# A change to a kernel

A Trainium2 kernel in raw Bass. Each change is traced through the code before it is run; then its result is given, and at the end why.

## The inputs

From the reference program:

~~~python
kernel_name = 'mk_xattn_ffn_d2_seqx_r4_3a98b7'
~~~

The reference program's inputs, by name, type and shape:

~~~text
x: float32 [4, 512, 512]
ctx_2048: float32 [4, 512, 512]
mask_BxS2_bk0: bool [4, 512]
L0_ffn_gate_w: float32 [1408, 512]
L0_ffn_up_w: float32 [1408, 512]
L0_ffn_down_w: float32 [512, 1408]
L0_ffn_gate_s: float32 [1408]
L0_ffn_up_s: float32 [1408]
L0_ffn_down_s: float32 [512]
L1_ffn_w_gate: float32 [2048, 512]
L1_ffn_w_up: float32 [2048, 512]
L1_ffn_w_down: float32 [512, 2048]
~~~

## The kernel

This version passes the check below. Parts that the changes do not touch are left out, as marked.

~~~python
import concourse.bass as bass
from concourse import mybir
from contextlib import ExitStack
T, D, B, S2 = 2048, 512, 4, 512
I0, I1 = 1408, 2048
P = 128
NT = T // P
TPB = NT // B
KD = D // P
C0, C1 = I0 // P, I1 // P
PAIRS = NT // 2
FP8_MAX, ACT_FLOOR, W_FLOOR = 448.0, 1e-4, 1e-6
Q_EPS, LN_EPS = 1e-5, 1e-5
HALF_OFFSET = 1536.0
ROUND_HALF = 2.0 ** 23 + 0x6600
ROUND_E4M3 = 1.5 * 2.0 ** 20
E4M3_LEAST = 2.0 ** -6
EXPONENT = 0x7F800000
MASKED = -1e30
ISQ_D, ISQ_I1 = float(D) ** -0.5, float(I1) ** -0.5
SM_SCALE = float(D) ** -0.5
def fused_blocks(nc, x, ctx_t, ctx_n, mask, gate_t, up_t, down_t, gate_s, up_s, down_s,
# ... lines 23 to 25 left out
    ALU = mybir.AluOpType
    ACT = mybir.ActivationFunctionType
    AX = mybir.AxisListType
    RMAX, RADD = bass.bass_isa.ReduceOp.max, bass.bass_isa.ReduceOp.add
    with ExitStack() as ctx:
        def sb(name, shape, dt=fp32):
            return ctx.enter_context(nc.sbuf_tensor(name, shape, dt))
        def sem(name):
            return ctx.enter_context(nc.semaphore(name))
        X = sb("X", [P, NT, D])
        H512 = sb("H512", [P, KD, D], fp16)
        H128 = sb("H128", [P, P])
        I32 = sb("I32", [P, P])
        I16 = sb("I16", [P, P], fp16)
        mhalf = sb("mhalf", [P, 1])
# ... lines 41 to 46 left out
        us = sb("us", [P, C0])
        ds_bc = sb("ds_bc", [P, D])
        one_bf = sb("one_bf", [1, P], bf16)
        one_f = sb("one_f", [1, P])
        mbias = sb("mbias", [1, B * S2], bf16)
        vrow = sb("vrow", [1, B])
        valid = sb("valid", [P, B])
# ... lines 54 to 57 left out
        thr = sb("thr", [P, 3])
        nthr = sb("nthr", [P, 3])
        cmx = sb("cmx", [P, B, 16])
        cmxa = sb("cmxa", [P, B, 16])
        cinv = sb("cinv", [P, B, 16])
        csd = sb("csd", [P, B, 16])
        KB = 256
        arena = sb("arena", [P, 161 * KB])
        def cut(kb, words, dt=fp32):
            a = arena[:, int(kb * KB):int(kb * KB) + words]
            return a if dt == fp32 else a.bitcast(dt)
# ... lines 69 to 72 left out
        ds_row = cut(158, 512)[0:1, :]
        ctxT = cut(96, 4096).rearrange("p (e k m) -> p e k m", e=2, k=KD)
        wdq = cut(112, 4096).rearrange("p (e k m) -> p e k m", e=2, k=KD)
# ... lines 76 to 103 left out
        HA = [cut(82 + 8 * u, 2048) for u in range(2)]
        HB = cut(98, 2048)
        HC = [cut(106 + 8 * u, 2048) for u in range(2)]
        hT = cut(122, 2048).rearrange("p (c m) -> p c m", c=C1)
        Y = cut(130, 2048)
        yr = cut(138, 2048)
        yrh = yr.bitcast(fp16).rearrange("p (c m t) -> p c m t", m=P, t=2)
        HD = cut(16, 2048)
# ... lines 112 to 123 left out
        ps = ctx.enter_context(nc.psum_tensor("ps", [P, 8, 512], fp32))
        def bank(i):
            return ps[:, i, :]
        def bank4(i):
            return ps[:, i, :].rearrange("p (k m) -> p k m", k=4)
        x_in = [sem(f"x_in{e}") for e in range(B)]
        x0_in = [sem("x_in_tile0"), sem("x_in_tile1")]
        cT0_in = [sem(f"cT_in0_{b}") for b in range(KD)]
        cT_in, const_in, row_in, had_in = [sem(f"cT_in{e}") for e in range(B)], sem("const_in"), sem("row_in"), sem("had_in")
        c_round, c_pround = sem("c_round"), sem("c_pool_round")
        gu_in, dn_in = sem("gate_up_in"), sem("down_in")
        w1a_in = [sem("w1a_in0"), sem("w1a_in1")]
        w1a_done = sem("w1a_done")
        w1_in = [sem("w1_in0"), sem("w1_in1")]
        w1_mark, w1_done = sem("w1_mark"), sem("w1_done")
        prep, ones_r, mask_r, wdq0_r, wdq_r, eye16 = (
            sem(n) for n in ("prep", "ones_ready", "mask_ready", "wdq0_ready", "wdq_ready", "eye16"))
        ds_ps, ds_r, valid_ps, valid_r = sem("ds_ps"), sem("ds_ready"), sem("valid_ps"), sem("valid_ready")
        c_amax0, c_amax, c_all, c_small, c_scaled, c_grid = (
            sem("c_" + n) for n in ("amax0", "amax", "all", "small", "scaled", "grid"))
        st_step, st_rstd = {}, {}
        for g in "abcd":
            st_step[g], st_rstd[g] = sem(g + "_stat"), sem(g + "_rstd")
# ... lines 147 to 152 left out
            sem("c_" + n) for n in ("xn_ready", "transposed", "xT_ready", "scores", "neg_max", "probs", "probs_transposed", "pT_ready", "readout", "norm", "added"))
# ... lines 154 to 159 left out
        x_v = x.rearrange("(t p) d -> p t d", p=P)
        out_v = out.rearrange("(t p) d -> p t d", p=P)
        def tile_of(t, j):
            return t[:, bass.ds(j, 1), :].rearrange("p a d -> p (a d)")
        def wait(eng, s, v):
            if not isinstance(v, int) or v > 0:
                eng.wait_ge(s, v)
        def tiles(eng, body, lead, lag, start=None):
            first = lag + 2 + lag % 2
            end = NT - lead - (NT - lead) % 2
            for k in range(-lead if start is None else start, first):
                body(k, k % 2)
            with eng.Fori(first // 2, end // 2) as pair:
                for u in range(2):
                    body(2 * pair + u, u)
            for k in range(end, NT + lag):
                body(k, k % 2)
        def blocks(t, e):
            return t[:, e, :, :].rearrange("p k (n m) -> p (k n) m", m=P)
        def spread(t, e):
            return t[:, e, :].unsqueeze(2).to_broadcast([P, 16, P])
        def on(j):
            return not isinstance(j, int) or 0 <= j < NT
        block = ctx.enter_context(nc.Block())
        w1_src = [w.rearrange("(k p) i -> p k i", p=P) for w in (wg_t, wu_t)] + [wd_t.rearrange("(c p) n -> p c n", p=P)]
        def w1_chunk(n):
            if n < 8:
                return w1_src[n // 4][:, n % 4, :]
            return w1_src[2][:, 4 * (n - 8):4 * (n - 8) + 4, :]
        @block.sync
        def _(sp):
            for dst, src in ((I32[:, :], eye), (mhalf[:, :], half)):
                sp.dma_start(dst, src).then_inc(const_in, 16)
            def ctx_load(e):
                if e >= 2:
                    sp.wait_ge(wdq0_r if e == 2 else wdq_r, KD if e == 2 else e - 2)
                sp.dma_start(ctxT[:, e % 2, :, :], ctx_t[e].rearrange("(k p) m -> p k m", p=P)).then_inc(cT_in[e], 16)
            def x_load(e):
                sp.dma_start(X[:, TPB * e:TPB * e + TPB, :], x_v[:, TPB * e:TPB * e + TPB, :]).then_inc(x_in[e], 16)
            for t in range(2):
                sp.dma_start(X[:, t, :], x_v[:, t, :]).then_inc(x0_in[t], 16)
            sp.dma_start(ctxT[:, 0, 3, :], ctx_t[0][3 * P:4 * P, :]).then_inc(cT0_in[3], 16)
            sp.dma_start(X[:, 2:4, :], x_v[:, 2:4, :]).then_inc(x_in[0], 16)
            for dst, src in ((gs[:, :], gate_s), (us[:, :], up_s), (ds_row[:, :], down_s), (cut(156, 512).bitcast(i32)[0:1, :], mask)):
                sp.dma_start(dst, src).then_inc(row_in, 16)
            sp.wait_ge(gu_in, 32)
            ctx_load(1)
            x_load(1)
            for dst, src in ((H128[:, :], had128), (H512[:, :, :], had512.rearrange("(k p) m -> p k m", p=P))):
                sp.dma_start(dst, src).then_inc(had_in, 16)
            x_load(2)
            x_load(3)
            def w1a_load(k):
                if k >= 2:
                    sp.wait_ge(w1a_done, 3 * (k - 1))
                for i in range(2):
                    sp.dma_start(w1a[k % 2][:, i, :], w1_src[i][:, k // 4, D * (k % 4):D * (k % 4) + D]).then_inc(w1a_in[k % 2], 16)
                sp.dma_start(w1a[k % 2][:, 2, :], w1_src[2][:, k, :]).then_inc(w1a_in[k % 2], 16)
            for k in range(NT):
                if k == 2:
                    ctx_load(2)
                elif k == 8:
                    ctx_load(3)
                w1a_load(k)
            sp.wait_ge(mask_r, 2)
            sp.wait_ge(ds_ps, 1)
            sp.wait_ge(a_add, NT)
            for e in range(B):
                if e:
                    sp.wait_ge(ctx2_in, 32 * e)
                for t, src in enumerate((ctx_t, ctx_n)):
                    sp.dma_start(ctxs[:, B - 1 - e, t, :, :], src[e].rearrange("(k p) m -> p k m", p=P)).then_inc(ctx2_in, 16)
            sp.wait_ge(w1a_done, 3 * NT)
            sp.wait_ge(b_add, NT)
            for n in range(12):
                if n >= 2:
                    sp.wait_ge(w1_done, n - 1)
                sp.dma_start(w1raw[n % 2], w1_chunk(n)).then_inc(w1_in[n % 2], 16)
            for j in range(NT):
                sp.wait_ge(d_add, j + 1)
                sp.dma_start(out_v[:, j, :], X[:, j, :]).then_inc(out_done, 16)
            sp.wait_ge(out_done, 16 * NT)
        @block.gpsimd
        def _(pool):
            def root(g, j, u):
                r = room[g]
                pool.wait_ge(st_step[g], 4 * j + 4)
                nc.gpsimd.tensor_tensor(rstd[r][:, u, :], ve[r][:, u, :], mhalf[:, :], ALU.pow).then_inc(st_rstd[g], 1)
            def maxima(e):
                if e == 0:
                    pool.wait_ge(c_amax0, KD)
                else:
                    pool.wait_ge(c_amax, e)
                nc.gpsimd.partition_all_reduce(cmxa[:, e, :], cmx[:, e, :], P, RMAX).then_inc(c_all, 1)
            def context_add(e, b):
                pool.wait_ge(c_grid, 8 * e + 2 * b + 2)
                nc.gpsimd.tensor_tensor(wdq[:, e % 2, b, :], wdq[:, e % 2, b, :], ctxT[:, e % 2, b, :], ALU.add).then_inc(c_pround, 1)
            def context_subtract(e, b):
                pool.wait_ge(c_pround, 8 * (e - 1) + b + 1)
                nc.gpsimd.tensor_tensor(wdq[:, e % 2, b, :], wdq[:, e % 2, b, :], ctxT[:, e % 2, b, :], ALU.subtract).then_inc(c_pround, 1)
            def context_back(e, b):
                pool.wait_ge(c_pround, 8 * (e - 1) + 4 + b + 1)
                part = wdq[:, e % 2, b, :].rearrange("p (n m) -> p n m", m=P)
                last = nc.gpsimd.tensor_tensor(part, part, spread(csd, e)[:, 4 * b:4 * b + 4, :], ALU.mult)
                if b == KD - 1:
                    last.then_inc(wdq_r, 1)
            pool.wait_ge(const_in, 32)
            root("a", 0, 0)
            root("a", 1, 1)
            maxima(0)
            for dst, src, done in ((gW, gate_t.rearrange("(k p) i -> p k i", p=P), gu_in),
                                   (uW, up_t.rearrange("(k p) i -> p k i", p=P), gu_in),
                                   (dW, down_t.rearrange("(c p) n -> p c n", p=P), dn_in)):
                pool.dma_start(dst, src).then_inc(done, 16)
            root("a", 2, 0)
            root("b", 0, 0)
            root("b", 1, 1)
            for g in range(PAIRS - 1):
                n0, n1, e = 2 * g + 2, 2 * g + 3, g // 2 + 1
                ahead = g % 2 == 0 and e < B
                root("a", n1, 1)
                if ahead:
                    maxima(e)
                    context_add(e, 0)
                    context_add(e, 1)
                root("b", n0, 0)
                if ahead:
                    context_add(e, 2)
                    context_add(e, 3)
                    for b in range(3):
                        context_subtract(e, b)
                root("b", n1, 1)
                if n0 + 2 < NT:
                    root("a", n0 + 2, 0)
                if ahead:
                    context_subtract(e, 3)
                    for b in range(KD):
                        context_back(e, b)
            pool.wait_ge(prep, 1)
            nc.gpsimd.partition_all_reduce(wtot[:, :], wsum[:, :], P, RADD).then_inc(prep, 1)
            tiles(pool, lambda k, u: on(k) and root("c", k, u), 0, 0)
            def pool_stages(j, u):
                pool.wait_ge(d_bf0, 2 * j + 2)
                for s, (src, dst) in enumerate(((HB, HA[u]), (HA[u], HD), (HD, HC[u]))):
                    if s:
                        pool.wait_ge(d_bfp, 6 * j + 2 * s)
                    else:
                        wait(pool, d_bfp, 6 * j)
                    if s == 2:
                        wait(pool, d_htp, 4 * j - 4)
# ... lines 310 to 312 left out
            def d_body(k, u):
                if on(k + 2):
                    root("d", k + 2, u)
                if on(k - 1):
                    pool_stages(k - 1, 1 - u)
            tiles(pool, d_body, 2, 1)
        def half_bank(i):
            return ps[:, i, :].bitcast(fp16).rearrange("p (c m) -> p c m", c=8)
        qT_bank = ps[:, 4, 0:256].bitcast(fp16).rearrange("p (k m) -> p k m", k=KD)
        @block.scalar
        def _(act):
            def context_scaled(e, b):
                act.wait_ge(c_small, 2 * e + 2)
                if b == 0:
                    wait(act, a_mm, 4 * e - 4)
                for n in range(4):
                    last = nc.scalar.activation(wdq[:, e % 2, b, n * P:n * P + P], ctxT[:, e % 2, b, n * P:n * P + P], ACT.Copy,
                                                scale=cinv[:, e, 4 * b + n:4 * b + n + 1])
                last.then_inc(c_scaled, 1)
            def first_context_back(b):
                act.wait_ge(c_round, 2 * b + 2)
                for n in range(4):
                    last = nc.scalar.activation(wdq[:, 0, b, n * P:n * P + P], wdq[:, 0, b, n * P:n * P + P], ACT.Copy,
                                                scale=csd[:, 0, 4 * b + n:4 * b + n + 1])
                last.then_inc(wdq0_r, 1)
            def a_scale(j):
                u = j % 2
                act.wait_ge(a_smalls, 3 * j + 3)
                wait(act, a_round, 4 * j - 4)
                for b in range(KD):
                    nc.scalar.activation(a_v[u][:, b * P:b * P + P], a_xn[u][:, b * P:b * P + P], ACT.Copy,
                                         scale=a_sm[:, u, 2, b:b + 1]).then_inc(a_v_r, 1)
            def a_back(j):
                u = j % 2
                act.wait_ge(a_round, 4 * j + 4)
                wait(act, a_tp, j - 1)
                for b in range(KD):
                    nc.scalar.activation(a_xdq[u][:, b * P:b * P + P], a_q[u][:, b * P:b * P + P], ACT.Copy,
                                         scale=a_sm[:, u, 1, b:b + 1]).then_inc(a_xdq_r, 1)
            def a_evac(j):
                act.wait_ge(a_tp, j + 1)
                wait(act, a_mm, j - 1)
                nc.scalar.activation(a_xT[j % 2], bank4(4), ACT.Copy).then_inc(a_xT_r, 1)
# ... lines 356 to 362 left out
            def b_evac(j):
                at = j % 4 * P
                act.wait_ge(b_tp, j + 1)
                wait(act, b_gu, C0 * (j // 2 - 1))
                nc.scalar.activation(xhT[:, :, at:at + P], bank4(2 + j % 2), ACT.Copy).then_inc(b_xh_r, 1)
            def b_silu(g, c):
                n = C0 * g + c
                act.wait_ge(b_gu, n + 1)
                wait(act, b_h_r, n - 1)
                nc.scalar.activation(b_sil[n % 2], bank(n % 2)[:, 0:2 * P], ACT.Silu, scale=gs[:, c:c + 1]).then_inc(b_sil_r, 1)
            def b_high(g, c):
                n, at = C0 * g + c, g % 2 * 2 * P
                act.wait_ge(b_h_r, n + 1)
                if c == 0:
                    wait(act, b_dn, 2 * g - 2)
                nc.scalar.activation(hh[:, c, at:at + 2 * P], b_h[n % 2], ACT.Copy).then_inc(b_hh_r, 1)
            def b_group(g):
                n0, n1, more = 2 * g + 2, 2 * g + 3, g + 1 < PAIRS
                e = g // 2 + 1
                ahead = g % 2 == 0 and e < B
                sums = (0, 0, 3, 5, 8, 10, 13, 16)
                for c in range(C0):
                    b_silu(g, c)
                    if c >= 1:
                        b_high(g, c - 1)
                    if more:
                        if c == 2:
                            a_back(n0)
                        if c == 4:
                            a_evac(n0)
                            a_scale(n1)
                        if c == 7:
                            a_back(n1)
                        if c == 8:
                            a_evac(n1)
                        if ahead and c in (5, 6):
                            context_scaled(e, 2 * c - 10)
                            context_scaled(e, 2 * c - 9)
                        if c in (0, 6, 9):
                            k = sums[g] + (0, 6, 9).index(c)
                            if k < sums[g + 1]:
                                weight_sums(k)
                    elif c == 6:
                        act.wait_ge(valid_ps, 1)
                        nc.scalar.activation(valid[:, :], bank(2)[:, 0:B], ACT.Copy).then_inc(valid_r, 1)
                b_high(g, C0 - 1)
                if more:
                    if n0 + 2 < NT:
                        a_scale(n0 + 2)
                    b_evac(n0)
                    b_evac(n1)
            for b in range(KD - 1):
                act.dma_start(ctxT[:, 0, b, :], ctx_t[0][b * P:b * P + P, :]).then_inc(cT0_in[b], 16)
            context_scaled(0, 0)
            context_scaled(0, 1)
# ... lines 418 to 437 left out
            def c_body(k, u):
                w = 1 - u
                if on(k + 1):
                    act.wait_ge(c_tp, k + 2)
                    wait(act, c_sc, k)
                    nc.scalar.activation(c_xT[w], bank4(w), ACT.Copy).then_inc(c_xT_r, 1)
                if on(k - 1):
                    act.wait_ge(c_ptp, k)
                    wait(act, c_ro, k - 2)
                    nc.scalar.activation(c_pT[w], bank4(4 + w), ACT.Copy).then_inc(c_pT_r, 1)
                if on(k):
                    act.wait_ge(c_neg, 2 * k + 2)
                    wait(act, c_ptp, k - 1)
                    wait(act, c_norm, 2 * k - 2)
                    nc.scalar.activation(c_p[u], bank(2 + u), ACT.Exp, bias=c_sm[:, u, 1:2], scale=SM_SCALE,
                                         accum_out=c_sm[:, u, 2:3]).then_inc(c_p_r, 1)
            tiles(act, c_body, 1, 1)
            def d_silu(k, u, n):
                i = 4 * k + n
                act.wait_ge(d_gu, i + 1)
                wait(act, d_h_r, i - 1)
                nc.scalar.activation(d_sil[n % 2], bank(2 * (n % 2)), ACT.Silu, scale=f_sm[:, u, 4:5]).then_inc(d_sil_r, 1)
# ... lines 460 to 520 left out
        def _(dve):
            V = nc.vector
# ... lines 523 to 532 left out
            def norm(g, j, u, dst, ready):
                r = room[g]
                dve.wait_ge(st_rstd[g], j + 1)
                V.tensor_scalar(dst, tile_of(X, j), mv[r][:, u, 0:1], rstd[r][:, u, :], ALU.subtract, ALU.mult).then_inc(ready, 1)
            def first_context_max(b):
                dve.wait_ge(cT0_in[b], 16)
                V.tensor_reduce(cmx[:, 0, 4 * b:4 * b + 4], ctxT[:, 0, b, :].rearrange("p (n m) -> p n m", m=P), AX.X, ALU.max,
                                apply_absolute_value=True).then_inc(c_amax0, 1)
            def context_max(e):
                dve.wait_ge(cT_in[e], 16)
                V.tensor_reduce(cmx[:, e, :], blocks(ctxT, e % 2), AX.X, ALU.max, apply_absolute_value=True).then_inc(c_amax, 1)
            def context_scales(e):
                dve.wait_ge(c_all, e + 1)
                V.tensor_scalar(csd[:, e, :], cmxa[:, e, :], W_FLOOR, 1.0 / FP8_MAX, ALU.max, ALU.mult).then_inc(c_small, 1)
                dve.wait_ge(c_small, 2 * e + 1)
                V.reciprocal(cinv[:, e, :], csd[:, e, :]).then_inc(c_small, 1)
            def context_grid(e, b):
                w, grid = wdq[:, e % 2, b, :], ctxT[:, e % 2, b, :]
                dve.wait_ge(c_scaled, 4 * e + b + 1)
                V.tensor_scalar(grid.bitcast(i32), w.bitcast(i32), EXPONENT, None, ALU.bitwise_and).then_inc(c_grid, 1)
                dve.wait_ge(c_grid, 8 * e + 2 * b + 1)
                V.tensor_scalar(grid, grid, E4M3_LEAST, ROUND_E4M3, ALU.max, ALU.mult).then_inc(c_grid, 1)
            def first_context_rounding(b):
                w, grid = wdq[:, 0, b, :], ctxT[:, 0, b, :]
                dve.wait_ge(c_grid, 2 * b + 2)
                V.tensor_tensor(w, w, grid, ALU.add).then_inc(c_round, 1)
                dve.wait_ge(c_round, 2 * b + 1)
                V.tensor_tensor(w, w, grid, ALU.subtract).then_inc(c_round, 1)
            def a_stats(j):
                if j < 2:
                    dve.wait_ge(x0_in[j], 16)
                else:
                    dve.wait_ge(x_in[j // 4], 16)
                stats("a", j, j % 2)
            def a_norm(j):
                u = j % 2
                wait(dve, a_v_r, 4 * j - 4)
                wait(dve, a_xdq_r, 4 * j - 4)
                norm("a", j, u, a_xn[u], a_xn_r)
                n = 3 * j
                a, back, to8 = (a_sm[:, u, i, :] for i in range(3))
                dve.wait_ge(a_xn_r, j + 1)
                V.tensor_reduce(a, a_xn[u].rearrange("p (b m) -> p b m", m=P), AX.X, ALU.max,
                                apply_absolute_value=True).then_inc(a_smalls, 1)
                dve.wait_ge(a_smalls, n + 1)
                V.tensor_scalar(back, a, ACT_FLOOR, 1.0 / FP8_MAX, ALU.max, ALU.mult).then_inc(a_smalls, 1)
                dve.wait_ge(a_smalls, n + 2)
                V.reciprocal(to8, back).then_inc(a_smalls, 1)
            def a_rounding(j):
                u, n = j % 2, 4 * j
                dve.wait_ge(a_v_r, 4 * j + 4)
                wait(dve, a_round, n)
                V.tensor_scalar(a_pow.bitcast(i32), a_v[u].bitcast(i32), EXPONENT, None, ALU.bitwise_and).then_inc(a_round, 1)
                dve.wait_ge(a_round, n + 1)
                V.tensor_scalar(a_grid, a_pow, E4M3_LEAST, ROUND_E4M3, ALU.max, ALU.mult).then_inc(a_round, 1)
                dve.wait_ge(a_round, n + 2)
                V.tensor_tensor(a_t, a_v[u], a_grid, ALU.add).then_inc(a_round, 1)
                dve.wait_ge(a_round, n + 3)
                wait(dve, a_xdq_r, 4 * j - 4)
                V.tensor_tensor(a_q[u], a_t, a_grid, ALU.subtract).then_inc(a_round, 1)
            def a_residual(j):
                dve.wait_ge(a_mm, j + 1)
                V.tensor_tensor(tile_of(X, j), tile_of(X, j), bank(5), ALU.add).then_inc(a_add, 1)
            def b_stats(j):
                dve.wait_ge(a_add, j + 1)
                stats("b", j, j % 2)
            def b_norm(j):
                wait(dve, b_tp, j - 3)
                norm("b", j, j % 2, b_xn[j % 4], b_xn_r)
            def b_low(j):
                at = j % 4 * P
                dve.wait_ge(b_xh_r, j + 1)
                V.tensor_tensor(xlT[:, :, at:at + P], bank4(2 + j % 2), xhT[:, :, at:at + P], ALU.subtract).then_inc(b_xl_r, 1)
            V.memset(one_f[:, :], 1.0).then_inc(ones_r, 1)
            V.memset(one_bf[:, :], 1.0).then_inc(ones_r, 1)
            dve.wait_ge(const_in, 32)
            V.tensor_copy(I16[:, :], I32[:, :]).then_inc(eye16, 1)
            a_stats(0)
            a_stats(1)
            for b in (3, 0, 1, 2):
                first_context_max(b)
            a_norm(0)
            context_scales(0)
            a_norm(1)
            context_grid(0, 0)
            first_context_rounding(0)
            a_rounding(0)
            for b in range(1, 3):
                context_grid(0, b)
                first_context_rounding(b)
            a_rounding(1)
            context_grid(0, 3)
            first_context_rounding(3)
            a_stats(2)
            a_norm(2)
            a_residual(0)
# ... lines 629 to 635 left out
            def mask_rows():
                dve.wait_ge(row_in, 64)
                V.tensor_reduce(vrow[:, :], mrow[:, :].rearrange("p (e m) -> p e m", e=B), AX.X, ALU.max).then_inc(mask_r, 1)
                V.tensor_scalar(mbias[:, :], mrow[:, :], 1.0, -MASKED, ALU.subtract, ALU.mult).then_inc(mask_r, 1)
            def weight_scales():
                dve.wait_ge(w1a_done, 3 * NT)
                V.tensor_reduce(wsum[:, :], wabs[:, :, :], AX.X, ALU.add).then_inc(prep, 1)
                dve.wait_ge(prep, 2)
                V.tensor_scalar(wscale[:, :], wtot[:, :], 1.0 / (D * I1), Q_EPS, ALU.mult, ALU.max).then_inc(prep, 1)
                dve.wait_ge(prep, 3)
                V.tensor_scalar(thr[:, :], wscale[:, :], 0.5, None, ALU.mult).then_inc(prep, 1)
                V.tensor_scalar(nthr[:, :], wscale[:, :], -0.5, None, ALU.mult).then_inc(prep, 1)
# ... lines 648 to 653 left out
            def h_low(g, c):
                n, at = C0 * g + c, g % 2 * 2 * P
                dve.wait_ge(b_hh_r, n + 1)
                if c == 0:
                    wait(dve, b_dn, 2 * g - 2)
                V.tensor_tensor(hl[:, c, at:at + 2 * P], b_h[n % 2], hh[:, c, at:at + 2 * P], ALU.subtract).then_inc(b_hl_r, 1)
# ... lines 660 to 666 left out
            def b_down(j):
                t = j % 4
                dve.wait_ge(b_dn, j + 1)
                wait(dve, b_add, j - 1)
                V.tensor_tensor(b_tmp[t % 2], bank(6 + t % 2), ds_bc[:, :], ALU.mult).then_inc(b_scaled, 1)
                dve.wait_ge(b_scaled, j + 1)
                V.tensor_tensor(tile_of(X, j), tile_of(X, j), b_tmp[t % 2], ALU.add).then_inc(b_add, 1)
            def b_group(g):
                n0, n1, more = 2 * g + 2, 2 * g + 3, g + 1 < PAIRS
                e = g // 2 + 1
                ahead = g % 2 == 0 and e < B
                for c in range(C0):
                    if c == 0 and g:
                        b_down(2 * g - 1)
                    b_hidden(g, c)
                    if c >= 1:
                        h_low(g, c - 1)
                    if more:
                        if c == 0:
                            a_rounding(n0)
                        if c == 2:
                            a_stats(n1)
                        if c == 3:
                            a_norm(n1)
                        if c == 4 and ahead:
                            context_max(e)
                        if c == 5:
                            if ahead:
                                context_scales(e)
                            a_rounding(n1)
                        if c == 6:
                            if ahead:
                                context_grid(e, 0)
                                context_grid(e, 1)
                            elif g == 5:
                                mask_rows()
                        if c == 7:
                            a_residual(n0)
                            b_stats(n0)
                        if c == 8 and ahead:
                            context_grid(e, 2)
                            context_grid(e, 3)
                        if c == 9:
                            b_norm(n0)
                    elif c == 2:
                        weight_scales()
                h_low(g, C0 - 1)
                if more:
                    if n0 + 2 < NT:
                        a_stats(n0 + 2)
                    a_residual(n1)
                    b_stats(n1)
                    if n0 + 2 < NT:
                        a_norm(n0 + 2)
                    b_norm(n1)
                    if g == 0:
                        dve.wait_ge(ds_r, 1)
                    b_down(2 * g)
                    b_low(n0)
                    b_low(n1)
            for g in range(PAIRS):
                b_group(g)
            def c_body(k, u):
                w = 1 - u
                if on(k + 2):
                    stats("c", k + 2, u)
                if on(k - 1):
                    dve.wait_ge(c_p_r, k)
                    wait(dve, c_add, k - 2)
                    V.reciprocal(c_sm[:, w, 3:4], c_sm[:, w, 2:3]).then_inc(c_norm, 1)
                    e = (k - 1) // 4
                    dve.wait_ge(c_norm, 2 * k - 1)
                    V.tensor_tensor(c_sm[:, w, 4:5], c_sm[:, w, 3:4], valid[:, bass.ds(e, 1)], ALU.mult).then_inc(c_norm, 1)
                if on(k + 2):
                    wait(dve, c_tp, k + 1)
                    norm("c", k + 2, u, c_xn[u], c_xn_r)
                if not isinstance(k, int) or 2 <= k < 14:
                    round_weights(k - 2, u, (k - 2) // 4)
                if on(k):
                    dve.wait_ge(c_sc, k + 1)
                    wait(dve, c_p_r, k - 1)
                    V.tensor_reduce(c_sm[:, u, 0:1], bank(2 + u), AX.X, ALU.max, negate=True).then_inc(c_neg, 1)
                    dve.wait_ge(c_neg, 2 * k + 1)
                    V.tensor_scalar(c_sm[:, u, 1:2], c_sm[:, u, 0:1], SM_SCALE, None, ALU.mult).then_inc(c_neg, 1)
                if on(k - 1):
                    dve.wait_ge(c_norm, 2 * k)
                    dve.wait_ge(c_ro, k)
                    V.scalar_tensor_tensor(tile_of(X, k - 1), bank(6 + w), c_sm[:, w, 4:5], tile_of(X, k - 1),
                                           ALU.mult, ALU.add).then_inc(c_add, 1)
# ... lines 756 to 847 left out
        def _(pe):
            M = nc.tensor.matmul
            def transposes(dst, src, eye_sb, done):
                for b in range(KD):
                    last = nc.tensor.transpose(dst[:, b, :], src[:, b * P:b * P + P], eye_sb)
                last.then_inc(done, 1)
            def a_turn(j):
                pe.wait_ge(a_xdq_r, 4 * j + 4)
                wait(pe, a_xT_r, j)
                transposes(bank4(4), a_xdq[j % 2], I32[:, :], a_tp)
            def a_product(j):
                e, u = j // 4, j % 2
                pe.wait_ge(a_xT_r, j + 1)
                wait(pe, a_add, j)
                wait(pe, wdq_r, e)
                for b in range(KD):
                    if e == 0:
                        pe.wait_ge(wdq0_r, b + 1)
                    last = M(bank(5), a_xT[u][:, b, :], wdq[:, e % 2, b, :], start=(b == 0), stop=(b == KD - 1))
                last.then_inc(a_mm, 1)
            def b_turn(j):
                pe.wait_ge(b_xn_r, j + 1)
                wait(pe, b_xl_r, j - 1)
                transposes(bank4(2 + j % 2), b_xn[j % 4], I32[:, :], b_tp)
            def gate_up_b(g, c):
                n, at = C0 * g + c, g % 2 * 2 * P
                wait(pe, b_h_r, n - 1)
                for i, W in enumerate((gW, uW)):
                    for b in range(KD):
                        for part in (xhT, xlT):
                            last = M(bank(n % 2)[:, 2 * P * i:2 * P * i + 2 * P], W[:, b, c * P:c * P + P], part[:, b, at:at + 2 * P],
                                     start=(b == 0 and part is xhT), stop=(b == KD - 1 and part is xlT))
                last.then_inc(b_gu, 1)
            def b_down(j):
                g, at = j // 2, j % 4 * P
                wait(pe, b_scaled, j - 1)
                for c in range(C0):
                    if j % 2 == 0:
                        pe.wait_ge(b_hl_r, C0 * g + c + 1)
                    for part in (hh, hl):
                        last = M(bank(6 + j % 2), part[:, c, at:at + P], dW[:, c, :],
                                 start=(c == 0 and part is hh), stop=(c == C0 - 1 and part is hl))
                last.then_inc(b_dn, 1)
            def b_group(g):
                n0, n1, more = 2 * g + 2, 2 * g + 3, g + 1 < PAIRS
                pe.wait_ge(b_xl_r, 2 * g + 2)
                for c in range(C0):
                    gate_up_b(g, c)
                    if more:
                        if c == 4:
                            a_turn(n0)
                        if c == 6:
                            a_product(n0)
                        if c == 8:
                            a_turn(n1)
                        if c == 10:
                            a_product(n1)
                    elif c == 4:
                        pe.wait_ge(mask_r, 2)
                        M(bank(2)[:, 0:B], one_f[:, :], vrow[:, :], start=True, stop=True).then_inc(valid_ps, 1)
                if g == 0:
                    pe.wait_ge(dn_in, 16)
                    pe.wait_ge(ds_r, 1)
                b_down(2 * g)
                if more:
                    b_turn(n0)
                    b_turn(n1)
                else:
                    c_body(-1, 1)
                b_down(2 * g + 1)
            def c_body(k, u):
                w = 1 - u
                if on(k + 1):
                    pe.wait_ge(c_xn_r, k + 2)
                    wait(pe, c_xT_r, k)
                    transposes(bank4(w), c_xn[w], I32[:, :], c_tp)
                if on(k - 1):
                    pe.wait_ge(c_p_r, k)
                    wait(pe, c_pT_r, k - 2)
                    transposes(bank4(4 + w), c_p[w], I32[:, :], c_ptp)
                if on(k):
                    e = k // 4
                    pe.wait_ge(ctx2_in, 32 * e + 32)
                    pe.wait_ge(c_xT_r, k + 1)
                    wait(pe, c_p_r, k - 1)
                    M(bank(2 + u), one_bf[:, :], mbias[:, bass.ds(S2 * e, S2)], start=True, stop=False)
                    for b in range(KD):
                        last = M(bank(2 + u), c_xT[u][:, b, :],
                                 ctxs[:, bass.ds(B - 1 - e, 1), 0, b, :].rearrange("p a m -> p (a m)"), start=False, stop=(b == KD - 1))
                    last.then_inc(c_sc, 1)
                if on(k - 1):
                    e = (k - 1) // 4
                    pe.wait_ge(c_pT_r, k)
                    wait(pe, c_add, k - 2)
                    for b in range(KD):
                        last = M(bank(6 + w), c_pT[w][:, b, :],
                                 ctxs[:, bass.ds(B - 1 - e, 1), 1, b, :].rearrange("p a m -> p (a m)"), start=(b == 0), stop=(b == KD - 1))
                    last.then_inc(c_ro, 1)
            pe.wait_ge(const_in, 32)
            a_turn(0)
            a_product(0)
            pe.wait_ge(ones_r, 2)
            pe.wait_ge(row_in, 64)
            M(bank(7), one_f[:, :], ds_row[:, :], start=True, stop=True).then_inc(ds_ps, 1)
            a_turn(1)
            a_product(1)
            b_turn(0)
            b_turn(1)
            pe.wait_ge(gu_in, 32)
            for g in range(PAIRS):
                b_group(g)
            pe.wait_ge(b_scaled, NT)
            pe.wait_ge(valid_r, 1)
            tiles(pe, c_body, 1, 1, 0)
# ... lines 962 to 1048 left out
def kernel(x, ctx_2048, mask_BxS2_bk0, L0_ffn_gate_w, L0_ffn_up_w, L0_ffn_down_w, L0_ffn_gate_s, L0_ffn_up_s,
# ... lines 1050 to 1076 left out
    args = [nc.dram_tensor(f"in_{n}", a.shape, mybir.dt.from_np(a.dtype), kind="ExternalInput").ap() for n, a in arrays.items()]
    out = nc.dram_tensor("out_x", (T, D), mybir.dt.float32, kind="ExternalOutput").ap()
# ... lines 1079 to 1082 left out
~~~

## The check

Each version is built for the chip and then run in the instruction-level simulator with its race detector on. The run must end, and the outputs must be finite and agree with the reference within bounds. A version can fail by a data race, a semaphore race, a deadlock, NaN or inf, wrong values, a read of memory that it has not written, or a refusal by the build. The simulator fills memory that was never written with NaN and refuses most reads of bytes that still belong to an earlier tile.

## Change 1, to the kernel above

~~~diff
--- before.py
+++ after.py
@@ -47,7 +47,8 @@
         us = sb("us", [P, C0])
         ds_bc = sb("ds_bc", [P, D])
         one_bf = sb("one_bf", [1, P], bf16)
-        one_f = sb("one_f", [1, P])
+        ones = sb("ones", [16, P])
+        one_f = ones[0:1, :]
         mbias = sb("mbias", [1, B * S2], bf16)
         vrow = sb("vrow", [1, B])
         valid = sb("valid", [P, B])
@@ -58,7 +59,8 @@
         thr = sb("thr", [P, 3])
         nthr = sb("nthr", [P, 3])
         cmx = sb("cmx", [P, B, 16])
-        cmxa = sb("cmxa", [P, B, 16])
+        cmx_top = sb("cmx_top", [16, B])
+        cmx_diag = sb("cmx_diag", [16, B, 16])
         cinv = sb("cinv", [P, B, 16])
         csd = sb("csd", [P, B, 16])
         KB = 256
@@ -136,11 +138,11 @@
         w1a_done = sem("w1a_done")
         w1_in = [sem("w1_in0"), sem("w1_in1")]
         w1_mark, w1_done = sem("w1_mark"), sem("w1_done")
-        prep, ones_r, mask_r, wdq0_r, wdq_r, eye16 = (
-            sem(n) for n in ("prep", "ones_ready", "mask_ready", "wdq0_ready", "wdq_ready", "eye16"))
+        prep, ones_r, mask_r, wdq_r, eye16 = (
+            sem(n) for n in ("prep", "ones_ready", "mask_ready", "wdq_ready", "eye16"))
         ds_ps, ds_r, valid_ps, valid_r = sem("ds_ps"), sem("ds_ready"), sem("valid_ps"), sem("valid_ready")
-        c_amax0, c_amax, c_all, c_small, c_scaled, c_grid = (
-            sem("c_" + n) for n in ("amax0", "amax", "all", "small", "scaled", "grid"))
+        c_amax0, c_amax, c_turned, c_top, c_all, c_small, c_scaled, c_grid = (
+            sem("c_" + n) for n in ("amax0", "amax", "max_turned", "max_top", "all", "small", "scaled", "grid"))
         st_step, st_rstd = {}, {}
         for g in "abcd":
             st_step[g], st_rstd[g] = sem(g + "_stat"), sem(g + "_rstd")
@@ -188,16 +190,16 @@
             return w1_src[2][:, 4 * (n - 8):4 * (n - 8) + 4, :]
         @block.sync
         def _(sp):
-            for dst, src in ((I32[:, :], eye), (mhalf[:, :], half)):
-                sp.dma_start(dst, src).then_inc(const_in, 16)
             def ctx_load(e):
                 if e >= 2:
-                    sp.wait_ge(wdq0_r if e == 2 else wdq_r, KD if e == 2 else e - 2)
+                    sp.wait_ge(wdq_r, KD * (e - 1))
                 sp.dma_start(ctxT[:, e % 2, :, :], ctx_t[e].rearrange("(k p) m -> p k m", p=P)).then_inc(cT_in[e], 16)
             def x_load(e):
                 sp.dma_start(X[:, TPB * e:TPB * e + TPB, :], x_v[:, TPB * e:TPB * e + TPB, :]).then_inc(x_in[e], 16)
-            for t in range(2):
-                sp.dma_start(X[:, t, :], x_v[:, t, :]).then_inc(x0_in[t], 16)
+            sp.dma_start(X[:, 0, :], x_v[:, 0, :]).then_inc(x0_in[0], 16)
+            for dst, src in ((mhalf[:, :], half), (I32[:, :], eye)):
+                sp.dma_start(dst, src).then_inc(const_in, 16)
+            sp.dma_start(X[:, 1, :], x_v[:, 1, :]).then_inc(x0_in[1], 16)
             sp.dma_start(ctxT[:, 0, 3, :], ctx_t[0][3 * P:4 * P, :]).then_inc(cT0_in[3], 16)
             sp.dma_start(X[:, 2:4, :], x_v[:, 2:4, :]).then_inc(x_in[0], 16)
             for dst, src in ((gs[:, :], gate_s), (us[:, :], up_s), (ds_row[:, :], down_s), (cut(156, 512).bitcast(i32)[0:1, :], mask)):
@@ -245,56 +247,47 @@
                 r = room[g]
                 pool.wait_ge(st_step[g], 4 * j + 4)
                 nc.gpsimd.tensor_tensor(rstd[r][:, u, :], ve[r][:, u, :], mhalf[:, :], ALU.pow).then_inc(st_rstd[g], 1)
-            def maxima(e):
-                if e == 0:
-                    pool.wait_ge(c_amax0, KD)
-                else:
-                    pool.wait_ge(c_amax, e)
-                nc.gpsimd.partition_all_reduce(cmxa[:, e, :], cmx[:, e, :], P, RMAX).then_inc(c_all, 1)
             def context_add(e, b):
                 pool.wait_ge(c_grid, 8 * e + 2 * b + 2)
                 nc.gpsimd.tensor_tensor(wdq[:, e % 2, b, :], wdq[:, e % 2, b, :], ctxT[:, e % 2, b, :], ALU.add).then_inc(c_pround, 1)
-            def context_subtract(e, b):
-                pool.wait_ge(c_pround, 8 * (e - 1) + b + 1)
+            def context_subtract(e, b, n):
+                pool.wait_ge(c_pround, n)
                 nc.gpsimd.tensor_tensor(wdq[:, e % 2, b, :], wdq[:, e % 2, b, :], ctxT[:, e % 2, b, :], ALU.subtract).then_inc(c_pround, 1)
             def context_back(e, b):
-                pool.wait_ge(c_pround, 8 * (e - 1) + 4 + b + 1)
+                if b < 2:
+                    pool.wait_ge(c_pround, 4 * e + 2 * b)
+                else:
+                    pool.wait_ge(c_round, 4 * e + 2 * b)
                 part = wdq[:, e % 2, b, :].rearrange("p (n m) -> p n m", m=P)
-                last = nc.gpsimd.tensor_tensor(part, part, spread(csd, e)[:, 4 * b:4 * b + 4, :], ALU.mult)
-                if b == KD - 1:
-                    last.then_inc(wdq_r, 1)
+                nc.gpsimd.tensor_tensor(part, part, spread(csd, e)[:, 4 * b:4 * b + 4, :], ALU.mult).then_inc(wdq_r, 1)
             pool.wait_ge(const_in, 32)
             root("a", 0, 0)
             root("a", 1, 1)
-            maxima(0)
             for dst, src, done in ((gW, gate_t.rearrange("(k p) i -> p k i", p=P), gu_in),
                                    (uW, up_t.rearrange("(k p) i -> p k i", p=P), gu_in),
                                    (dW, down_t.rearrange("(c p) n -> p c n", p=P), dn_in)):
                 pool.dma_start(dst, src).then_inc(done, 16)
+            context_add(0, 1)
+            context_subtract(0, 1, 1)
             root("a", 2, 0)
             root("b", 0, 0)
             root("b", 1, 1)
             for g in range(PAIRS - 1):
                 n0, n1, e = 2 * g + 2, 2 * g + 3, g // 2 + 1
-                ahead = g % 2 == 0 and e < B
                 root("a", n1, 1)
-                if ahead:
-                    maxima(e)
-                    context_add(e, 0)
-                    context_add(e, 1)
+                if g % 2 == 1 and e < B:
+                    context_back(e, 2)
+                    context_back(e, 3)
                 root("b", n0, 0)
-                if ahead:
-                    context_add(e, 2)
-                    context_add(e, 3)
-                    for b in range(3):
-                        context_subtract(e, b)
                 root("b", n1, 1)
                 if n0 + 2 < NT:
                     root("a", n0 + 2, 0)
-                if ahead:
-                    context_subtract(e, 3)
-                    for b in range(KD):
-                        context_back(e, b)
+                if g % 2 == 0 and e < B:
+                    for b in range(2):
+                        context_add(e, b)
+                        context_subtract(e, b, 4 * e - 1 + 2 * b)
+                    context_back(e, 0)
+                    context_back(e, 1)
             pool.wait_ge(prep, 1)
             nc.gpsimd.partition_all_reduce(wtot[:, :], wsum[:, :], P, RADD).then_inc(prep, 1)
             tiles(pool, lambda k, u: on(k) and root("c", k, u), 0, 0)
@@ -330,11 +323,14 @@
                                                 scale=cinv[:, e, 4 * b + n:4 * b + n + 1])
                 last.then_inc(c_scaled, 1)
             def first_context_back(b):
-                act.wait_ge(c_round, 2 * b + 2)
+                if b == 1:
+                    act.wait_ge(c_pround, 2)
+                else:
+                    act.wait_ge(c_round, 2 * b + 2 if b == 0 else 2 * b)
                 for n in range(4):
                     last = nc.scalar.activation(wdq[:, 0, b, n * P:n * P + P], wdq[:, 0, b, n * P:n * P + P], ACT.Copy,
                                                 scale=csd[:, 0, 4 * b + n:4 * b + n + 1])
-                last.then_inc(wdq0_r, 1)
+                last.then_inc(wdq_r, 1)
             def a_scale(j):
                 u = j % 2
                 act.wait_ge(a_smalls, 3 * j + 3)
@@ -395,9 +391,6 @@
                             a_back(n1)
                         if c == 8:
                             a_evac(n1)
-                        if ahead and c in (5, 6):
-                            context_scaled(e, 2 * c - 10)
-                            context_scaled(e, 2 * c - 9)
                         if c in (0, 6, 9):
                             k = sums[g] + (0, 6, 9).index(c)
                             if k < sums[g + 1]:
@@ -407,6 +400,9 @@
                         nc.scalar.activation(valid[:, :], bank(2)[:, 0:B], ACT.Copy).then_inc(valid_r, 1)
                 b_high(g, C0 - 1)
                 if more:
+                    if ahead:
+                        for b in range(KD):
+                            context_scaled(e, b)
                     if n0 + 2 < NT:
                         a_scale(n0 + 2)
                     b_evac(n0)
@@ -541,9 +537,14 @@
             def context_max(e):
                 dve.wait_ge(cT_in[e], 16)
                 V.tensor_reduce(cmx[:, e, :], blocks(ctxT, e % 2), AX.X, ALU.max, apply_absolute_value=True).then_inc(c_amax, 1)
+            def context_top(e):
+                dve.wait_ge(c_turned, e + 1)
+                V.tensor_reduce(cmx_top[:, e:e + 1], ps[0:16, 2, 0:P], AX.X, ALU.max).then_inc(c_top, 1)
+                dve.wait_ge(c_top, 2 * e + 1)
+                V.tensor_scalar(cmx_diag[:, e, :], I32[0:16, 0:16], cmx_top[:, e:e + 1], None, ALU.mult).then_inc(c_top, 1)
             def context_scales(e):
                 dve.wait_ge(c_all, e + 1)
-                V.tensor_scalar(csd[:, e, :], cmxa[:, e, :], W_FLOOR, 1.0 / FP8_MAX, ALU.max, ALU.mult).then_inc(c_small, 1)
+                V.tensor_scalar(csd[:, e, :], ps[:, 2, 256:272], W_FLOOR, 1.0 / FP8_MAX, ALU.max, ALU.mult).then_inc(c_small, 1)
                 dve.wait_ge(c_small, 2 * e + 1)
                 V.reciprocal(cinv[:, e, :], csd[:, e, :]).then_inc(c_small, 1)
             def context_grid(e, b):
@@ -552,11 +553,11 @@
                 V.tensor_scalar(grid.bitcast(i32), w.bitcast(i32), EXPONENT, None, ALU.bitwise_and).then_inc(c_grid, 1)
                 dve.wait_ge(c_grid, 8 * e + 2 * b + 1)
                 V.tensor_scalar(grid, grid, E4M3_LEAST, ROUND_E4M3, ALU.max, ALU.mult).then_inc(c_grid, 1)
-            def first_context_rounding(b):
-                w, grid = wdq[:, 0, b, :], ctxT[:, 0, b, :]
-                dve.wait_ge(c_grid, 2 * b + 2)
+            def context_rounding(e, b, n):
+                w, grid = wdq[:, e % 2, b, :], ctxT[:, e % 2, b, :]
+                dve.wait_ge(c_grid, 8 * e + 2 * b + 2)
                 V.tensor_tensor(w, w, grid, ALU.add).then_inc(c_round, 1)
-                dve.wait_ge(c_round, 2 * b + 1)
+                dve.wait_ge(c_round, n + 1)
                 V.tensor_tensor(w, w, grid, ALU.subtract).then_inc(c_round, 1)
             def a_stats(j):
                 if j < 2:
@@ -603,7 +604,7 @@
                 at = j % 4 * P
                 dve.wait_ge(b_xh_r, j + 1)
                 V.tensor_tensor(xlT[:, :, at:at + P], bank4(2 + j % 2), xhT[:, :, at:at + P], ALU.subtract).then_inc(b_xl_r, 1)
-            V.memset(one_f[:, :], 1.0).then_inc(ones_r, 1)
+            V.memset(ones[:, :], 1.0).then_inc(ones_r, 1)
             V.memset(one_bf[:, :], 1.0).then_inc(ones_r, 1)
             dve.wait_ge(const_in, 32)
             V.tensor_copy(I16[:, :], I32[:, :]).then_inc(eye16, 1)
@@ -611,18 +612,19 @@
             a_stats(1)
             for b in (3, 0, 1, 2):
                 first_context_max(b)
+            context_top(0)
             a_norm(0)
             context_scales(0)
             a_norm(1)
             context_grid(0, 0)
-            first_context_rounding(0)
+            context_grid(0, 1)
+            context_rounding(0, 0, 0)
             a_rounding(0)
-            for b in range(1, 3):
-                context_grid(0, b)
-                first_context_rounding(b)
+            context_grid(0, 2)
+            context_rounding(0, 2, 2)
             a_rounding(1)
             context_grid(0, 3)
-            first_context_rounding(3)
+            context_rounding(0, 3, 4)
             a_stats(2)
             a_norm(2)
             a_residual(0)
@@ -688,42 +690,43 @@
                             a_stats(n1)
                         if c == 3:
                             a_norm(n1)
-                        if c == 4 and ahead:
-                            context_max(e)
                         if c == 5:
-                            if ahead:
-                                context_scales(e)
                             a_rounding(n1)
-                        if c == 6:
-                            if ahead:
-                                context_grid(e, 0)
-                                context_grid(e, 1)
-                            elif g == 5:
-                                mask_rows()
                         if c == 7:
                             a_residual(n0)
                             b_stats(n0)
-                        if c == 8 and ahead:
-                            context_grid(e, 2)
-                            context_grid(e, 3)
                         if c == 9:
                             b_norm(n0)
+                        if ahead:
+                            if c == 4:
+                                context_max(e)
+                            if c == 8:
+                                context_top(e)
+                            if c == 10:
+                                context_scales(e)
+                        elif e < B and c in (1, 4):
+                            context_rounding(e, 2 + c // 4, 4 * e + 2 + 2 * (c // 4))
+                        elif g == 6 and c == 6:
+                            mask_rows()
                     elif c == 2:
                         weight_scales()
                 h_low(g, C0 - 1)
                 if more:
-                    if n0 + 2 < NT:
-                        a_stats(n0 + 2)
                     a_residual(n1)
                     b_stats(n1)
                     if n0 + 2 < NT:
+                        a_stats(n0 + 2)
+                    b_norm(n1)
+                    if n0 + 2 < NT:
                         a_norm(n0 + 2)
-                    b_norm(n1)
                     if g == 0:
                         dve.wait_ge(ds_r, 1)
+                    b_low(n0)
                     b_down(2 * g)
-                    b_low(n0)
                     b_low(n1)
+                    if ahead:
+                        for b in range(KD):
+                            context_grid(e, b)
             for g in range(PAIRS):
                 b_group(g)
             def c_body(k, u):
@@ -859,15 +862,25 @@
                 e, u = j // 4, j % 2
                 pe.wait_ge(a_xT_r, j + 1)
                 wait(pe, a_add, j)
-                wait(pe, wdq_r, e)
                 for b in range(KD):
-                    if e == 0:
-                        pe.wait_ge(wdq0_r, b + 1)
+                    if e == 0 or j % 4 == 0:
+                        pe.wait_ge(wdq_r, KD * e + b + 1)
                     last = M(bank(5), a_xT[u][:, b, :], wdq[:, e % 2, b, :], start=(b == 0), stop=(b == KD - 1))
                 last.then_inc(a_mm, 1)
+            def max_turn(e):
+                if e == 0:
+                    pe.wait_ge(c_amax0, KD)
+                else:
+                    pe.wait_ge(c_amax, e)
+                nc.tensor.transpose(ps[0:16, 2, 0:P], cmx[:, e, :], I32[:, :]).then_inc(c_turned, 1)
+            def max_spread(e):
+                pe.wait_ge(c_top, 2 * e + 2)
+                M(ps[:, 2, 256:272], ones[:, :], cmx_diag[:, e, :], start=True, stop=True).then_inc(c_all, 1)
             def b_turn(j):
                 pe.wait_ge(b_xn_r, j + 1)
                 wait(pe, b_xl_r, j - 1)
+                if j % 2 == 0:
+                    pe.wait_ge(c_small, 2 * min((j + 2) // 4, B - 1) + 2)
                 transposes(bank4(2 + j % 2), b_xn[j % 4], I32[:, :], b_tp)
             def gate_up_b(g, c):
                 n, at = C0 * g + c, g % 2 * 2 * P
@@ -890,6 +903,8 @@
                 last.then_inc(b_dn, 1)
             def b_group(g):
                 n0, n1, more = 2 * g + 2, 2 * g + 3, g + 1 < PAIRS
+                e = g // 2 + 1
+                ahead = g % 2 == 0 and e < B
                 pe.wait_ge(b_xl_r, 2 * g + 2)
                 for c in range(C0):
                     gate_up_b(g, c)
@@ -902,9 +917,13 @@
                             a_turn(n1)
                         if c == 10:
                             a_product(n1)
+                        if ahead and c == 6:
+                            max_turn(e)
+                        if ahead and c == 9:
+                            max_spread(e)
                     elif c == 4:
                         pe.wait_ge(mask_r, 2)
-                        M(bank(2)[:, 0:B], one_f[:, :], vrow[:, :], start=True, stop=True).then_inc(valid_ps, 1)
+                        M(bank(2)[:, 0:B], one_f, vrow[:, :], start=True, stop=True).then_inc(valid_ps, 1)
                 if g == 0:
                     pe.wait_ge(dn_in, 16)
                     pe.wait_ge(ds_r, 1)
@@ -944,12 +963,14 @@
                                  ctxs[:, bass.ds(B - 1 - e, 1), 1, b, :].rearrange("p a m -> p (a m)"), start=(b == 0), stop=(b == KD - 1))
                     last.then_inc(c_ro, 1)
             pe.wait_ge(const_in, 32)
+            max_turn(0)
+            pe.wait_ge(ones_r, 2)
+            max_spread(0)
+            pe.wait_ge(row_in, 64)
+            M(bank(7), one_f, ds_row[:, :], start=True, stop=True).then_inc(ds_ps, 1)
             a_turn(0)
+            a_turn(1)
             a_product(0)
-            pe.wait_ge(ones_r, 2)
-            pe.wait_ge(row_in, 64)
-            M(bank(7), one_f[:, :], ds_row[:, :], start=True, stop=True).then_inc(ds_ps, 1)
-            a_turn(1)
             a_product(1)
             b_turn(0)
             b_turn(1)
~~~

### Trace

1. The hunks, in order.
- `one_f` becomes row 0 of `ones` [16,128]. `cmxa` goes; `cmx_top` [16,4] and `cmx_diag` [16,4,16] come.
- `wdq0_r` merges into `wdq_r`. `c_turned` and `c_top` are new.
- SP: DMA order, and `ctx_load` waits `wdq_r >= KD*(e-1)`.
- Pool: `maxima` removed, adds/subtracts only for b=0,1 (b=1 for e=0), new thresholds, backs split over two groups.
- ACT: `first_context_back` waits, `context_scaled` moved to the group tail.
- DVE: `context_top`, scales read from bank 2, `context_rounding`, prologue and group order.
- PE: `max_turn`, `max_spread` on bank 2, a `c_small` wait in `b_turn`, prologue order.

2. Operands of the new maximum. `transpose(ps[0:16, 2, 0:P], cmx[:, e, :], I32)` turns [128,16] into [16,128]. The reduce gives 16 maxima. `I32[0:16,0:16]` times the [16,1] scalar gives a diagonal. `ones` (K=16, M=128) times [16,16] gives [128,16], column n equal to top n on every partition, the layout `cmxa` had. DVE reads PSUM with one tensor input, and each matmul stays in one bank. Legal.

3. First writes. All 16 rows of `ones` are memset, and PE waits `ones_r >= 2`. `cmx[:,0,:]` is complete at `c_amax0 >= 4`. DVE has waited `const_in` before using I32, and PE too. `cmx_diag` waits `c_top >= 2e+1`; `max_spread` waits `2e+2`. `one_f` is now an AP, used without a slice; a leftover `[:, :]` would still be valid.

4. Can bank 2 be touched by two engines at once? For e=0, the turn precedes the DVE reduce through `c_turned`, the spread waits `c_top >= 2`, the DVE read waits `c_all`, and `b_turn(0)` waits `c_small >= 2`. For e=1, `max_turn` sits at c=6 of g=0, after `b_xl_r >= 2`, so ACT's evacuation and DVE's `b_low` of tiles 0 and 1 are finished. `b_turn(2)` waits 2*1+2=4. For e=2, `b_turn(6)` waits 6; for e=3, `b_turn(10)` waits 8; `b_turn(14)` is capped at 8. The odd groups have no new use. `start=True` in the spread clears bits of finished data only. No conflict in the printed lines; `weight_sums` is hidden and its output is not known.

5. `c_pround` by hand. e=0: add 1, subtract waits 1 and gives 2. e=1: add 3, subtract waits 4*1-1=3 and gives 4, add 5, waits 5, gives 6; the backs wait 4 and 6. e=2: 7, 8, 9, 10, with subtract waits 7 and 9 and back waits 8 and 10. e=3 ends at 14, back waits 12 and 14. Exact.

6. `c_round` by hand. e=0: b0 with n=0 gives 2; b2 with n=2 gives 4; b3 with n=4 gives 6. ACT waits 2 for b0, 4 for b2, 6 for b3, and `c_pround >= 2` for b1. e=1 in g=1: c=1 gives b=2, n=6, ending at 8; c=4 gives b=3, n=8, ending at 10. Pool waits 8 and 10. e=3: n=14 and 16, ending 18; Pool waits 16 and 18. Exact.

7. `wdq_r` has two incrementing engines. Could Pool's fifth arrive before ACT's fourth and let SP's wait for 4 pass? Pool's `context_back(1,0)` follows its add, which waits `c_grid >= 10`, which follows DVE's wait `c_scaled >= 5`, which ACT issues after its four backs. The Trainium skill, on the tensor and PSUM pages, says ACT's queue is strict FIFO. Ordered. e=2 and e=3 are Pool alone.

8. WAR on ctxT and wdq. `ctx_load(2)` waits 4, meaning all four e=0 blocks went back, each after its own subtract. `ctx_load(3)` waits 8. `context_scaled(2,0)` waits `a_mm >= 4`, `(3,0)` waits 8, and later blocks follow in ACT order. `a_product(4)` waits 5..8; products 5..7 follow on PE. Closed.

9. Deadlock, prologue. PE: turn 0, spread 0, `row_in` (SP loads free of waits), ds product, `a_turn(0)`, `a_turn(1)`, `a_product(0)`. DVE `context_top(0)` needs only the first; `context_scales(0)` the second. `a_turn(1)` needs `a_xT_r >= 1` and `a_xdq_r >= 8`; `a_back(1)` needs `a_round >= 8` and `a_tp >= 0`, nothing from product 0. Pool's `context_add(0,1)` waits `c_grid >= 4`, before `a_stats(2)` on DVE, and needs `c_scaled >= 2`, which ACT gives first. ACT's remaining prologue is hidden; DVE's other requests to it keep their relative order.

10. Deadlock, g=0. DVE c=4 max, PE c=6 turn, DVE c=8 top, PE c=9 spread, DVE c=10 scales. PE's `gate_up_b` at c=9 waits `b_h_r >= 8`, satisfied by c<=7. In the tail, ACT scales blocks (`c_small >= 4`), then `a_scale(4)`, which needs DVE's `a_norm(4)`, which needs Pool `root("a",4)`. Pool takes b2, b3, a4, matching DVE's `b_stats(3)` then `a_stats(4)`. `b_low(2)` needs PE's `b_turn(2)` after `b_down(0)`; that needs `h_low(0,10)`, already issued. DVE grids come last, and Pool's adds wait for them after a4.

11. Deadlock, g=1. DVE c=1 rounds b2, c=2 stats 5, c=3 `a_norm(5)` needs Pool a5, which precedes `context_back(1,2)`; c=4 rounds b3. Pool then finishes `wdq_r` 8 and PE's product 4 at c=6 proceeds. DVE c=7 waits for that product afterwards. g=3 and g=5 repeat this. No cycle.

12. `mask_rows` moves from g=5 to g=6, c=6. PE's valid product is in g=7 and SP's `mask_r` wait follows all w1a loads, so no w1a load depends on it. Whether `mrow` shares bytes with w1a is hidden, but no wait in the old order protected them by `mask_r` either: SP issues w1a loads before that wait.

13. `stats` is hidden. The swap of `a_stats(n0+2)` and `b_stats(n1)` uses the rooms of groups a and b; the steps' own waits cannot be shown.

14. Space: `cmxa`'s 256 bytes are replaced by 256 + 16, before padding. The total cannot be formed; growth is tiny. One semaphore more.

15. Weighing: no fault is found. The riskiest access is the shared use of bank 2, closed by `pe.wait_ge(c_small, 2 * min((j + 2) // 4, B - 1) + 2)` and the group-start `b_xl_r` wait. The second is the joint `wdq_r`, closed by the chain in step 7. The forecast is a pass, with the residue in hidden lines.

Verdict before the run: it passes the check (chance of passing: 84 in 100).

### Result

The version passed the check. It also gave the right result on a Trainium2 chip.

## Why change 1 passed

A near version deadlocked:

~~~text
DeadlockException: Deadlock detected!
simulate(): machine quiescent with 62 timeline(s) still parked — deadlock:
  core 0 I-235: parked on SemWait { wait: SyncWait { sync_type: semaphore, id: 144, ant_name: Some("c_grid"), wait_mode: sem_ge_imm, wait_value: Some(14), wait_reg: None }, receive_overhead_ns: 35 }
  core 0 I-2377: parked on SemWait { wait: SyncWait { sync_type: semaphore, id: 144, ant_name: Some("c_grid"), wait_mode: sem_ge_imm, wait_value: Some(13), wait_reg: None }, receive_overhead_ns: 7 }
[cut]
~~~

From that version to this one (the hunks that bear on the fault; 4 others are left out):

~~~diff
--- before.py
+++ after.py
@@ -286,8 +284,9 @@
                     root("a", n0 + 2, 0)
                 if g % 2 == 0 and e < B:
-                    context_add(e, 2)
-                    context_subtract(e, 2, 4 * e - 1)
-                    context_add(e, 3)
-                    context_subtract(e, 3, 4 * e + 1)
+                    for b in range(2):
+                        context_add(e, b)
+                        context_subtract(e, b, 4 * e - 1 + 2 * b)
+                    context_back(e, 0)
+                    context_back(e, 1)
             pool.wait_ge(prep, 1)
             nc.gpsimd.partition_all_reduce(wtot[:, :], wsum[:, :], P, RADD).then_inc(prep, 1)
@@ -727,5 +726,5 @@
                     b_low(n1)
                     if ahead:
-                        for b in (2, 3, 0, 1):
+                        for b in range(KD):
                             context_grid(e, b)
             for g in range(PAIRS):
~~~

The place that could most easily have broken is the block order of the exponent grid. `context_grid` increments `c_grid` twice per block, and its second instruction waits `dve.wait_ge(c_grid, 8 * e + 2 * b + 1)`. That fixed number is right only if the blocks run as 0, 1, 2, 3. After e=0 the count is 8. In the passing version, b=0 of e=1 raises it to 9 and waits 9, b=1 reaches 11 and waits 11, and so on to 16. The line that keeps this is `for b in range(KD):` around `context_grid(e, b)`.

The near version ran `for b in (2, 3, 0, 1):`. Its first instruction for b=2 raised the count from 8 to 9, then DVE waited for 8+4+1 = 13. Nothing else increments `c_grid`. Pool meanwhile called `context_add(e, 2)`, which waits 8+4+2 = 14. The message shows exactly waits of 13 and 14 on `c_grid`. The message names no engines, but in the printed lines 13 comes only from the wait inside `context_grid`, and 14 from Pool's add (`context_rounding` waits by the same formula, but it runs on DVE, which is already held at 13). The changed Pool order takes blocks 0 and 1 first, so its adds wait 10 and 12, which the new order supplies. The rule comes from the code, and the message confirms it.

The trace in hindsight. The forecast was right. Steps 5, 6, 7 and 9 to 11 carry it: they count `c_pround`, `c_round` and `wdq_r` and follow the engine orders without a cycle. The near version's fault sits in a place never counted: the wait inside `context_grid` for `8 * e + 2 * b + 1`. Step 7 uses `c_grid >= 10` and step 10 says the grids come last, but neither checks that the block order meets 9, 11, 13 and 15. Steps 4, 9, 12 and 13 leave doubts on left-out lines (`weight_sums`, the ACT prologue, `mrow`, `stats`). The passes in the simulator and on the chip show no failure from them in those runs.

To carry over. When a change reorders blocks whose waits compute a count from the block index, count the semaphore in the new issue order, including the wait between the two instructions of one block.
